# A change to a kernel

A Trainium2 kernel in raw Bass. Each change is traced through the code before it is run; then its result is given, and at the end why.

## The inputs

From the reference program:

~~~python
kernel_name = 'mk_adaln_ffn_d2_seqx_r8_b1fe20'
~~~

The reference program's inputs, by name, type and shape:

~~~text
x: float32 [8, 128, 512]
itok_B_3_7: int32 [8]
itok_B_1_7: int32 [8]
L0_cond_weight: float32 [8, 512, 512]
L0_ffn_weight: float32 [512, 512]
L0_ffn_bias: float32 [512]
L0_ffn_lora_A: float32 [3, 16, 512]
L0_ffn_lora_B: float32 [3, 512, 16]
L0_ffn_lora_start_indices: int32 [4]
L1_cond_weight: float32 [512, 512]
L1_cond_bias: float32 [512]
L1_cond_lora_a_weights: float32 [8, 16, 512]
L1_cond_lora_b_weights: float32 [8, 512, 16]
L1_cond_scaling_factors: float32 [8]
L1_ffn_W: float32 [512, 512]
L1_ffn_b: float32 [512]
L1_ffn_A: float32 [512, 32]
L1_ffn_Bmat: float32 [32, 512]
L1_ffn_LiMEs: float32 [8, 32]
~~~

## The kernel

This version passes the check below. Parts that the changes do not touch are left out, as marked.

~~~python
from contextlib import ExitStack
import concourse.bass as bass
from concourse import mybir
F32 = mybir.dt.float32
F32R = mybir.dt.float32r
I32 = mybir.dt.int32
ALU = mybir.AluOpType
ACT = mybir.ActivationFunctionType
AX = mybir.AxisListType
P = 128
EPS = 1e-6
GAMMA = 0.5
SOFT_TOPK_TEMP = 0.5
ALPHA = 16.0
NB, S, D = 8, 128, 512
C = D // P
NP = NB // 2
NL0, NL1, RANK = 3, 8, 16
K1 = NB * RANK
R, NE = 32, 8
NS = R + 2 * NE
SCALING = ALPHA / R
IDS = NB + 1 + NL0 + 1
EARLY = {"small": C * NS, "b1c": C, "b2c": C, "b3": 1, "ids": IDS}
AL = {"a_t": C * P, "l_t": NE}
LATE = {"bias": D, "bm": D, "lr": R}
G = 4
K2 = 2 * RANK
REST = slice(4 * RANK, 6 * RANK)
def width(pack):
    return sum(pack.values())
def place(pack, name):
    at = 0
    for n, w in pack.items():
        if n == name:
            return slice(at, at + w)
        at += w
def build(nc, x, W0, W1, W23, g0, g1, scale, early, al, late, b0_rows, be_rows, out):
    ctx = ExitStack()
    with ctx:
        def sb(name, shape, dt=F32):
            return ctx.enter_context(nc.sbuf_tensor(name, shape, dt))
        def sem(name):
            return ctx.enter_context(nc.semaphore(name))
        RING = 3
        w_in = sb("w_in", [P, RING, C * D])
        w_hi = sb("w_hi", [P, 2, C, D], F32R)
        w_lo = sb("w_lo", [P, 2, C, D], F32R)
        w1_hi = sb("w1_hi", [P, C, D], F32R)
        w1_lo = sb("w1_lo", [P, C, D], F32R)
# ... lines 51 to 62 left out
        b0 = sb("b0", [P, NP, D], F32R)
        be = sb("be", [P, NP, D + NS], F32R)
# ... lines 65 to 101 left out
        rows1 = x_in[:, NP - 1].rearrange("p c s -> p (c s)")
        rows0 = x_in[:, NP - 2].rearrange("p c s -> p (c s)")
        ae_rows = c0_row[0:2 * NS, 1]
        def flat(ap):
            return ap.rearrange("p c s -> p (c s)")
        b1_hi = flat(c0_hi[:, 1, 0:2]).rearrange("p (c k) -> p c k", k=K1)
        b1_lo = flat(c0_hi[:, 1, 2:4]).rearrange("p (c k) -> p c k", k=K1)
        b0_parts = flat(c0_lo[:, 1]).rearrange("p (t d) -> p t d", t=2)
# ... lines 110 to 121 left out
        lg, lgd, mx, sub, ex, prob, gate, wgt, tot = (
            free[1][:, NB * (P + place(spots, n).start):NB * (P + place(spots, n).stop)]
            .rearrange("p (b e) -> p b e", b=4 if n == "tot" else NB) for n in spots)
        zp_hi = flat(c0_hi[:, 1, 0:1]).rearrange("p (b r) -> p b r", b=NB)
        z_parts = c0_hi[:, 0].rearrange("p c s -> p (c s)").rearrange("p (b s) -> p b s", b=NB)
        out_sb = free[2].rearrange("p (n d) -> p n d", d=D)
        bank = [ctx.enter_context(nc.psum_tensor(f"bank{n}", [P, D], F32)) for n in range(8)]
        w23_landed = [sem(f"w23_landed{c}") for c in range(C)]
        w2_0_landed = sem("w2_0_landed")
        w_landed = [[sem(f"w_landed{b}_{h}") for h in range(2)] for b in range(NB)]
        w1_landed = [sem(f"w1_landed{h}") for h in range(2)]
        x_landed = [sem(f"x_landed{i}") for i in range(NP)]
        early_landed, al_landed = sem("early_landed"), sem("al_landed")
        g0_landed, g1_landed, s_landed = sem("g0_landed"), sem("g1_landed"), sem("s_landed")
        b0_stored, be_stored, w3_landed = sem("b0_stored"), sem("be_stored"), sem("w3_landed")
        b0_landed, be_landed = sem("b0_landed"), sem("be_landed")
        late_landed = sem("late_landed")
        out_stored = [sem(f"out_stored{n}") for n in range(4)]
        ident_zero, ident_done, iota_done = sem("ident_zero"), sem("ident_done"), sem("iota_done")
        warm_done, ones_r_done = sem("warm_done"), sem("ones_r_done")
        rows_step, rows_done = sem("rows_step"), sem("rows_done")
        bw_step, bw_hi_done, bw_lo_done = sem("bw_step"), sem("bw_hi_done"), sem("bw_lo_done")
        ones_done, ldiag_step = sem("ones_done"), sem("ldiag_step")
        ident_r_done, bm_hi_done, bm_done = sem("ident_r_done"), sem("bm_hi_done"), sem("bm_done")
        id_step, adapters_done, block_done = sem("id_step"), sem("adapters_done"), sem("block_done")
        a0_ready, a0_hi_done, a0_done = sem("a0_ready"), sem("a0_hi_done"), sem("a0_done")
        b0_hi_done, b0_done = sem("b0_hi_done"), sem("b0_done")
        a1_ready, a1_hi_done, a1_done = sem("a1_ready"), sem("a1_hi_done"), sem("a1_done")
        b1_ready, b1_hi_done, b1_lo_done = sem("b1_ready"), sem("b1_hi_done"), sem("b1_lo_done")
        b2_hi_done, b2_lo_done = sem("b2_hi_done"), sem("b2_lo_done")
        w2_hi0_done, w2_hi_done, w2_lo_done = sem("w2_hi0_done"), sem("w2_hi_done"), sem("w2_lo_done")
# ... lines 153 to 178 left out
        out_ready, out_done = sem("out_ready"), sem("out_done")
        def chunk(ap, c):
            return ap[:, P * c:P * (c + 1)]
        def tok(ap, b):
            return ap[..., S * (b % 2):S * (b % 2 + 1)]
        def columns(step):
            return slice(0, D) if step < NB - 1 else slice(D // 2 * (step - NB + 1), D // 2 * (step - NB + 2))
        def f32(ap):
            return ap.bitcast(F32)
        def w23_in(c, which):
            at = 2 * D * (c % 2) + D * which
            return w_in[:, c // 2, at:at + D]
        order = [0, 1, 2, "w1"] + list(range(3, NB))
        def w_slot(b):
            n = order.index(b)
            return (n + 2) % RING
        def raw(b, h):
            half = C * D // 2
            return w_in[:, w_slot(b), half * h:half * (h + 1)].rearrange("p (c d) -> p c d", d=D)
        def part(ap, h):
            return ap[:, 2 * h:2 * h + 2]
        w3_slot, W3_AFTER = (len(order) + 2) % RING, order[len(order) - 3]
        w3_again = w_in[:, w3_slot].rearrange("p (c d) -> p c d", d=D)
        def pairs(ap):
            return ap.rearrange("p (n k) -> p n k", k=K2)
        engines = ctx.enter_context(nc.Block())
        @engines.sync
        def _(sp):
            def load_x(i):
                sp.dma_start(flat(x_in[:, i]), x[i]).then_inc(x_landed[i], 16)
            def load_w23(c):
                at = 2 * D * (c % 2)
                sp.dma_start(w_in[:, c // 2, at:at + 2 * D], W23[c]).then_inc(w23_landed[c], 16)
            sp.dma_start(w_in[:, 0, D:2 * D], W23[0][:, D:2 * D]).then_inc(w23_landed[0], 16)
            load_w23(1)
            load_w23(2)
# ... lines 215 to 217 left out
            slot, half = w_slot("w1"), C * D // 2
            sp.wait_ge(w_landed[2][1], 16)
            sp.wait_ge(w_hi_done, 2)
            sp.wait_ge(w_lo_done, 2)
            for h in range(2):
                sp.dma_start(w_in[:, slot, half * h:half * (h + 1)],
                             W1[:, half * h:half * (h + 1)]).then_inc(w1_landed[h], 16)
            def spread(parts, rows, stored):
                src = f32(parts[:, 0]).unsqueeze(1).to_broadcast([P, G - 1, parts.shape[-1]])
                sp.dma_start(rows[0:G - 1].rearrange("g p d -> p g d"), src).then_inc(stored, 16)
                sp.dma_start(rows[G - 1], f32(parts[:, 1])).then_inc(stored, 16)
            def gathered(rows):
                return rows.rearrange("g (k i) d -> (g k) (i d)", i=NP)
            sp.wait_ge(b0_hi_done, 1)
            sp.wait_ge(b0_done, 1)
            spread(b0_parts, b0_rows, b0_stored)
            sp.wait_ge(b0_stored, 32)
            sp.dma_start(f32(flat(b0[:])), gathered(b0_rows)).then_inc(b0_landed, 16)
            sp.wait_ge(a0_ready, 1)
            sp.wait_ge(w_landed[3][1], 16)
            load_x(2)
            sp.wait_ge(a1_ready, 1)
            load_x(3)
            sp.wait_ge(be_hi_done, 1)
            sp.wait_ge(be_done, 1)
            sp.wait_ge(bes_hi_done, 1)
            sp.wait_ge(bes_done, 1)
            spread(be_parts, be_rows, be_stored)
            sp.wait_ge(be_stored, 32)
            sp.dma_start(f32(flat(be[:])), gathered(be_rows)).then_inc(be_landed, 16)
            sp.wait_ge(al_ready, 1)
            sp.dma_start(late_t[:], late).then_inc(late_landed, 16)
            sp.wait_ge(w_hi_done, 2 * W3_AFTER + 2)
            sp.wait_ge(w_lo_done, 2 * W3_AFTER + 2)
            sp.dma_start(w3_again, W23.rearrange("c p n -> p c n")[:, :, D:]).then_inc(w3_landed, 16)
            for step in range(NB + 1):
                b, at = min(step, NB - 1), columns(step)
                sp.wait_ge(out_done, step + 1)
                sp.dma_start(out[b][:, at], out_sb[:, b % 4, at]).then_inc(out_stored[b % 4], 16)
            for n in range(4):
                sp.wait_ge(out_stored[n], 32 if n < 3 else 48)
        @engines.gpsimd
        def _(pool):
            def load_w(b):
                slot = w_slot(b)
                n = order.index(b)
                if n == 1:
                    pool.wait_ge(w2_lo_done, 2)
                    pool.wait_ge(w3_lo_done, 2)
                elif n == 2:
                    pool.wait_ge(w2_lo_done, 4)
                    pool.wait_ge(w3_lo_done, 4)
                elif n >= 3 and order[n - 3] == "w1":
                    pool.wait_ge(w1_hi_done, 2)
                    pool.wait_ge(w1_lo_done, 2)
                elif n >= 3:
                    pool.wait_ge(w_hi_done, 2 * order[n - 3] + 2)
                    pool.wait_ge(w_lo_done, 2 * order[n - 3] + 2)
                half = C * D // 2
                for h in range(2):
                    row = bass.IndirectOffsetOnAxis(ap=rows_i[:, h, b:b + 1], axis=0)
                    nc.gpsimd.indirect_dma_start(w_in[:, slot, half * h:half * (h + 1)], None, W0,
                                                 row).then_inc(w_landed[b][h], 16)
            nc.gpsimd.iota(rows_i[:], [[1, 2], [0, NB]], base=0, channel_multiplier=2)
            nc.gpsimd.iota(part_i[:], [[0, 5]], base=0, channel_multiplier=1).then_inc(iota_done, 1)
            nc.gpsimd.memset(ident[:], 0.0).then_inc(ident_zero, 1)
            pool.wait_ge(ident_zero, 1)
            nc.gpsimd.affine_select(out=ident[:], in_=ident[:], compare_op=ALU.not_equal, fill=1.0, base=0,
                                    pattern=[[-1, P]], channel_multiplier=1).then_inc(ident_done, 1)
            nc.gpsimd.memset(ones_f[:], 1.0).then_inc(ones_done, 1)
            pool.wait_ge(rows_done, 1)
            load_w(0)
            pool.wait_ge(adapters_done, 1)
            row1 = bass.IndirectOffsetOnAxis(ap=adapter_i[:, 1:2], axis=0)
            nc.gpsimd.indirect_dma_start(rows1, None, g1, row1).then_inc(g1_landed, 16)
            load_w(1)
            pool.wait_ge(adapters_done, 2)
            row0 = bass.IndirectOffsetOnAxis(ap=adapter_i[:, 0:1], axis=0)
            nc.gpsimd.indirect_dma_start(rows0, None, g0, row0).then_inc(g0_landed, 16)
            nc.gpsimd.indirect_dma_start(s_c[:], None, scale, row1).then_inc(s_landed, 16)
            load_w(2)
            pool.wait_ge(b0_stored, 32)
            for b in range(3, NB):
                load_w(b)
            pool.wait_ge(late_landed, 16)
            nc.gpsimd.affine_select(out=l_diag[:], in_=l_rep.unsqueeze(1).to_broadcast([NB * NE, NB, R]),
                                    compare_op=ALU.is_ge, fill=0.0, base=0, pattern=[[-NE, NB], [0, R]],
                                    channel_multiplier=1).then_inc(ldiag_step, 1)
            pool.wait_ge(ldiag_step, 1)
            nc.gpsimd.affine_select(out=l_diag[:], in_=l_diag[:], compare_op=ALU.is_ge, fill=0.0,
                                    base=NE - 1, pattern=[[NE, NB], [0, R]],
                                    channel_multiplier=-1).then_inc(ldiag_step, 1)
        @engines.scalar
        def _(act):
            def x_high(i):
                act.wait_ge(x_landed[i], 16)
                nc.scalar.copy(x_hi[:, i], x_in[:, i]).then_inc(x_hi_done, 1)
            def w_high(b, half=range(2)):
                for h in half:
                    if b >= 2 and h == 0:
                        act.wait_ge(c0_ready, b - 1)
                    elif b == 1 and h == 0:
                        act.wait_ge(ae_ready, 1)
                    act.wait_ge(w_landed[b][h], 16)
                    nc.scalar.copy(part(w_hi[:, b % 2], h), raw(b, h)).then_inc(w_hi_done, 1)
            def w1_high(half):
                act.wait_ge(be_ready, 1)
                for h in half:
                    act.wait_ge(w1_landed[h], 16)
                    nc.scalar.copy(part(w1_hi[:], h), raw("w1", h)).then_inc(w1_hi_done, 1)
            def m_high(m):
                act.wait_ge(m_ready, m + 1)
                nc.scalar.copy(m_hi[:, m], bank[m][:]).then_inc(m_hi_done, 1)
            def low0_high(i):
                act.wait_ge(block_done, 1)
                act.wait_ge(low0_ready, i + 1)
                if i >= 1:
                    act.wait_ge(y_ready, 2 * i)
                for j in range(2):
                    at = slice(S * j, S * (j + 1))
                    last = nc.scalar.activation(low0[:, at], bank[6][:, at], ACT.Copy, scale=block[:, j:j + 1])
                last.then_inc(low0_hi_done, 1)
            def low1_high(i):
                act.wait_ge(low1_ready, i + 1)
                if i == 0:
                    act.wait_ge(be_stored, 32)
                for j in range(2):
                    last = nc.scalar.activation(low1[:, 2 * i + j], bank[7][:, S * j:S * (j + 1)], ACT.Copy,
                                                scale=block[:, j:j + 1])
                last.then_inc(low1_hi_done, 1)
            def adapters_high(t, ps):
                return nc.scalar.copy(t[:, :, 1:], pairs(ps).unsqueeze(2).to_broadcast([P, C * NP, G - 1, K2]))
            def save_c0(b):
                if b == 1:
                    act.wait_ge(aet_ready, 1)
                if b >= 2:
                    act.wait_ge(c0t_ready, b - 1)
                act.wait_ge(c0_ready, b + 1)
                nc.scalar.copy(c0_row[:, b % 2], bank[b % 2][:]).then_inc(c0_saved, 1)
            def c0_high(b):
                if b >= 4:
                    act.wait_ge(y_ready, 2 * (b // 2 - 1))
                act.wait_ge(c0t_ready, b + 1)
                nc.scalar.copy(tok(c0_hi[:, (b // 2) % 2], b),
                               bank[2 + b % 2][:].rearrange("p (c s) -> p c s", s=S)).then_inc(c0t_hi_done, 1)
            def x1_high(i, h):
                act.wait_ge(x1_summed, 2 * i + h + 1)
                nc.scalar.copy(part(x_hi[:, i], h), part(x_in[:, i], h)).then_inc(x1_hi_done, 1)
            act.dma_start(w_in[:, 0, 0:D], W23[0][:, 0:D]).then_inc(w2_0_landed, 16)
            act.dma_start(early_t[:], early).then_inc(early_landed, 16)
            act.dma_start(late_t[0:R, 0:width(AL)], al).then_inc(al_landed, 16)
            for c in range(C):
                act.wait_ge(w23_landed[c], 16)
# ... lines 371 to 384 left out
            for m in range(C):
                m_high(m)
            act.wait_ge(b1_ready, 1)
            nc.scalar.copy(flat(b1_hi), bank[7][:]).then_inc(b1_hi_done, 1)
            act.wait_ge(g0_landed, 16)
            nc.scalar.copy(b0_parts[:, 0], rows0[:, D:2 * D]).then_inc(b0_hi_done, 1)
            act.wait_ge(ae_ready, 1)
            nc.scalar.copy(ae_rows, bank[5][0:2 * NS, :]).then_inc(ae_saved, 1)
# ... lines 393 to 396 left out
            act.wait_ge(s_landed, 16)
            nc.scalar.activation(be_parts[:, 0, 0:D], bank[4][:], ACT.Copy, scale=s_c[:]).then_inc(be_hi_done, 1)
            save_c0(1)
            c0_high(0)
            act.wait_ge(a0_ready, 1)
            adapters_high(a0, bank[6][:]).then_inc(a0_hi_done, 1)
            w1_high((0,))
# ... lines 404 to 406 left out
            act.wait_ge(smalls_ready, 1)
            nc.scalar.activation(bes_f[:], bank[7][:, 0:NS], ACT.Copy, scale=s_c[:]).then_inc(bes_saved, 1)
            low0_high(0)
            w_high(3)
            act.wait_ge(a1_ready, 1)
            adapters_high(a1, bank[5][:]).then_inc(a1_hi_done, 1)
            x_high(2)
# ... lines 414 to 450 left out
            act.wait_ge(gate_in, 1)
            nc.scalar.activation(gate[:], gate[:], ACT.Exp, scale=-1.0 / SOFT_TOPK_TEMP).then_inc(gate_exp, 1)
            act.wait_ge(zp_hi_done, 1)
            hi2 = f32(zp_hi[:]).unsqueeze(2).to_broadcast([P, NB, 2, R])
# ... lines 455 to 460 left out
        def _(dve):
            def x_low(i):
                dve.wait_ge(x_hi_done, i + 1)
                nc.vector.tensor_tensor(x_lo[:, i], x_in[:, i], f32(x_hi[:, i]), ALU.subtract).then_inc(x_lo_done, 1)
            def w_low(b, half=range(2)):
                for h in half:
                    if b >= 2 and h == 0:
                        dve.wait_ge(c0_ready, b - 1)
                    elif b == 1 and h == 0:
                        dve.wait_ge(ae_ready, 1)
                    dve.wait_ge(w_hi_done, 2 * b + h + 1)
                    nc.vector.tensor_tensor(part(w_lo[:, b % 2], h), raw(b, h), f32(part(w_hi[:, b % 2], h)),
                                            ALU.subtract).then_inc(w_lo_done, 1)
            def c0_low(b):
                if b >= 4:
                    dve.wait_ge(y_ready, 2 * (b // 2 - 1))
                dve.wait_ge(c0t_hi_done, b + 1)
                nc.vector.tensor_tensor(tok(c0_lo[:, (b // 2) % 2], b),
                                        bank[2 + b % 2][:].rearrange("p (c s) -> p c s", s=S),
                                        f32(tok(c0_hi[:, (b // 2) % 2], b)), ALU.subtract).then_inc(c0t_lo_done, 1)
            def low0_low(i):
                if i >= 1:
                    dve.wait_ge(y_ready, 2 * i)
                dve.wait_ge(low0_hi_done, i + 1)
                for j in range(2):
                    at = slice(S * j, S * (j + 1))
                    last = nc.vector.scalar_tensor_tensor(low0[REST, at], bank[6][REST, at],
                                                          block[REST, j:j + 1], f32(low0[REST, at]),
                                                          ALU.mult, ALU.subtract)
                last.then_inc(low0_lo_done, 1)
            def low1_low(i):
                dve.wait_ge(low1_hi_done, i + 1)
                for j in range(2):
                    b = 2 * i + j
                    last = nc.vector.scalar_tensor_tensor(low1[REST, b], bank[7][REST, S * j:S * (j + 1)],
                                                          block[REST, j:j + 1], f32(low1[REST, b]),
                                                          ALU.mult, ALU.subtract)
                last.then_inc(low1_lo_done, 1)
            def small_saved(i):
                dve.wait_ge(zt_ready, i + 1)
                nc.vector.tensor_scalar(z_t[:, 2 * S * i:2 * S * (i + 1)],
                                        bank[ZT_BANK[i]][0:2 * NS, 0:2 * S],
                                        bias_small[:, 0:1], None, ALU.add).then_inc(zt_saved, 1)
            def m_low(m):
                dve.wait_ge(m_hi_done, m + 1)
                nc.vector.tensor_tensor(m_lo[:, m], bank[m][:], f32(m_hi[:, m]),
                                        ALU.subtract).then_inc(m_lo_done, 1)
            def x1_low(i, h):
                dve.wait_ge(x1_hi_done, 2 * i + h + 1)
                nc.vector.tensor_tensor(part(x_lo[:, i], h), part(x_in[:, i], h), f32(part(x_hi[:, i], h)),
                                        ALU.subtract).then_inc(x1_lo_done, 1)
            def x1_sum(i, h):
                dve.wait_ge(y_ready, 2 * i + h + 1)
                for m in (2 * h, 2 * h + 1):
                    y = bank[4 + h][:, 2 * S * (m % 2):2 * S * (m % 2 + 1)]
                    last = nc.vector.scalar_tensor_tensor(x_in[:, i, m], y, bias1_c[:, m:m + 1], x_in[:, i, m],
                                                          ALU.add, ALU.add)
                last.then_inc(x1_summed, 1)
            steps = [0]
            def step(ins):
                steps[0] += 1
                ins.then_inc(id_step, 1)
            def w0_rows():
                dve.wait_ge(iota_done, 1)
                dve.wait_ge(early_landed, 16)
                id0_i = ids_i[:, 0:NB].unsqueeze(1).to_broadcast([P, 2, NB])
                nc.vector.scalar_tensor_tensor(rows_i[:], id0_i, float(2 * P), rows_i[:], ALU.mult,
                                               ALU.add).then_inc(rows_done, 1)
            def adapter_rows():
                def bits(at, shift, mask):
                    step(nc.vector.tensor_scalar(part_i[:, at:at + 1], part_i[:, 0:1], shift, mask,
                                                 ALU.logical_shift_right, ALU.bitwise_and))
                bits(1, 0, NP - 1)
                bits(2, 2, RANK - 1)
                bits(3, 6, 1)
                bits(4, 4, 1)
                step(nc.vector.tensor_copy(ids_f[:], ids_i[:, NB:]))
                dve.wait_ge(id_step, steps[0])
                step(nc.vector.tensor_copy(part_f[:], part_i[:]))
                dve.wait_ge(id_step, steps[0])
                pair, rank, second, stacked = (part_f[:, n:n + 1] for n in (1, 2, 3, 4))
                step(nc.vector.scalar_tensor_tensor(count[:, 0:1], pair, 2.0, second, ALU.mult, ALU.add))
                step(nc.vector.tensor_scalar(block[:, 0:1], stacked, 0.0, None, ALU.is_equal))
                nc.vector.tensor_scalar(block[:, 1:2], stacked, 1.0, None, ALU.is_equal).then_inc(block_done, 1)
                nc.vector.scalar_tensor_tensor(adapter_i[:, 1:2], ids_f[:, 0:1], float(RANK), rank,
                                               ALU.mult, ALU.add).then_inc(adapters_done, 1)
                dve.wait_ge(id_step, steps[0])
                step(nc.vector.tensor_scalar(started[:], ids_f[:, 1:], count[:, 0:1], None, ALU.is_le))
                dve.wait_ge(id_step, steps[0])
                step(nc.vector.tensor_reduce(count[:, 1:2], started[:], AX.X, ALU.add))
                dve.wait_ge(id_step, steps[0])
                step(nc.vector.tensor_scalar(count[:, 2:3], count[:, 1:2], -1.0, 0.0, ALU.add, ALU.max))
                dve.wait_ge(id_step, steps[0])
                nc.vector.scalar_tensor_tensor(adapter_i[:, 0:1], count[:, 2:3], float(RANK), rank,
                                               ALU.mult, ALU.add).then_inc(adapters_done, 1)
                dve.wait_ge(block_done, 1)
            nc.vector.memset(warm[:], 0.0).then_inc(warm_done, 1)
            for c in range(C):
# ... lines 559 to 562 left out
                nc.vector.tensor_tensor(w1_lo[:, c], w23_in(c, 1), f32(w1_hi[:, c]),
                                        ALU.subtract).then_inc(w3_lo_done, 1)
                dve.wait_ge(w2_hi_done if c else w2_hi0_done, c or 1)
                nc.vector.tensor_tensor(w_lo[:, 1, c], w23_in(c, 0), f32(w_hi[:, 1, c]),
                                        ALU.subtract).then_inc(w2_lo_done, 1)
# ... lines 568 to 584 left out
            dve.wait_ge(b1_hi_done, 1)
            nc.vector.tensor_tensor(flat(b1_lo), bank[7][:], f32(flat(b1_hi)), ALU.subtract).then_inc(b1_lo_done, 1)
            dve.wait_ge(b0_hi_done, 1)
            nc.vector.tensor_tensor(b0_parts[:, 1], rows0[:, D:2 * D], f32(b0_parts[:, 0]),
# ... lines 589 to 657 left out
            low1_low(NP - 2)
            dve.wait_ge(w3_landed, 16)
            dve.wait_ge(c0t_ready, NB - 1)
            dve.wait_ge(late_landed, 16)
# ... lines 662 to 668 left out
            def small_sum(h):
                dve.wait_ge(zr_ready, h + 1)
                ps = bank[ZR_BANK[h]][:, 0:4 * 2 * NS].rearrange("p (b n) -> p b n", n=2 * NS)
                nc.vector.tensor_copy(zr[:, 4 * h:4 * h + 4], ps[:, :, 0:NS]).then_inc(zr_step, 1)
                dve.wait_ge(zr_step, h + 1)
                nc.vector.tensor_tensor(zr[:, 4 * h:4 * h + 4], ps[:, :, NS:2 * NS], zr[:, 4 * h:4 * h + 4],
                                        ALU.add).then_inc(zr_done, 1)
# ... lines 676 to 685 left out
            nc.vector.tensor_reduce(top[:], zr[:, :, R:NS].rearrange("p b (g e) -> p g b e", g=2), AX.XY, ALU.max,
                                    apply_absolute_value=True).then_inc(top_done, 1)
            dve.wait_ge(topt_ready, 1)
            nc.vector.tensor_reduce(r2[:, 0:1], bank[4][0:2, 0:S].rearrange("p (n two) -> p n two", two=2)[:, :, 1],
                                    AX.X, ALU.max).then_inc(r_step, 1)
            dve.wait_ge(r_step, 1)
            nc.vector.tensor_scalar(r2[:, 1:2], r2[:, 0:1], EPS, None, ALU.max).then_inc(r_step, 1)
            dve.wait_ge(r_step, 2)
            nc.vector.reciprocal(r2[:, 0:1], r2[:, 1:2]).then_inc(r_step, 1)
# ... lines 695 to 698 left out
            dve.wait_ge(lg_step, 1)
            nc.vector.tensor_scalar(lgd[:], zr[:, :, R + NE:NS], r_b[:, 1:2], None, ALU.mult).then_inc(lg_step, 1)
            dve.wait_ge(lg_step, 2)
            nc.vector.scalar_tensor_tensor(lg[:], zr[:, :, R:R + NE], r_b[:, 0:1], lgd[:], ALU.mult,
                                           ALU.add).then_inc(lg_step, 1)
            dve.wait_ge(lg_step, 3)
            for b in range(NB):
                last = nc.vector.max(mx[:, b], lg[:, b])
            last.then_inc(lg_step, 1)
            dve.wait_ge(lg_step, 4)
            nc.vector.tensor_tensor(sub[:, :, 0:NE], lg[:], mx[:, :, 0:1].to_broadcast([P, NB, NE]), ALU.subtract)
# ... lines 710 to 721 left out
            dve.wait_ge(gate_exp, 1)
            nc.vector.tensor_scalar(gate[:], gate[:], 1.0, None, ALU.add).then_inc(prob_step, 1)
            dve.wait_ge(prob_step, 4)
            nc.vector.reciprocal(gate[:], gate[:]).then_inc(prob_step, 1)
# ... lines 726 to 729 left out
            dve.wait_ge(prob_step, 7)
            nc.vector.tensor_scalar(tot[:, 3], tot[:, 2], 1e-9, None, ALU.add).then_inc(prob_step, 1)
            dve.wait_ge(prob_step, 8)
            nc.vector.reciprocal(tot[:, 0], tot[:, 3]).then_inc(prob_step, 1)
# ... lines 734 to 758 left out
        def _(pe):
            mm = nc.tensor.matmul
            def product(o, parts, start=True, stop=True):
                for n, (st, mv) in enumerate(parts):
                    ins = mm(o, st, mv, start=start and n == 0, stop=stop and n == len(parts) - 1)
                return ins
            def three(hi, lo, mhi, mlo):
                return [(hi, mhi), (hi, mlo), (lo, mhi)]
            def wide(o, at, parts):
                for n, (st, mv) in enumerate(parts):
                    ins = mm(o[:, at:at + mv.shape[-1]], st, mv, start=n == 0, stop=n == len(parts) - 1)
                return ins
            def layer_a(b):
                i = b // 2
                if b >= 2:
                    pe.wait_ge(c0_saved, b - 1)
                else:
                    pe.wait_ge(m_lo_done, b + 1)
                pe.wait_ge(x_hi_done, i + 1)
                pe.wait_ge(x_lo_done, i + 1)
                for h in range(2):
                    pe.wait_ge(w_hi_done, 2 * b + h + 1)
                    pe.wait_ge(w_lo_done, 2 * b + h + 1)
                    parts = []
                    for c in (2 * h, 2 * h + 1):
                        parts += three(tok(x_hi[:, i, c], b), tok(x_lo[:, i, c], b), w_hi[:, b % 2, c], w_lo[:, b % 2, c])
                    last = product(bank[b % 2][:], parts, start=h == 0, stop=h == 1)
                last.then_inc(c0_ready, 1)
            def turn_c0(b):
                pe.wait_ge(c0_saved, b + 1)
                if b >= 2:
                    pe.wait_ge(c0t_lo_done, b - 1)
                elif b == 1:
                    pe.wait_ge(m_lo_done, C)
                else:
                    pe.wait_ge(ae_summed, 1)
                for c in range(C):
                    last = nc.tensor.transpose(bank[2 + b % 2][:, S * c:S * (c + 1)], chunk(c0_row[:, b % 2], c),
                                               ident[:])
                last.then_inc(c0t_ready, 1)
            def low_rank(o, adapters, i, hi, lo):
                parts = []
                for c in range(C):
                    st = adapters[:, NP * c + i].rearrange("p g k -> p (g k)")
                    parts += [(st, hi[:, c]), (st, lo[:, c])]
                return product(o, parts)
            def layer_low0(i):
                pe.wait_ge(c0t_lo_done, 2 * i + 2)
                if i >= 1:
                    pe.wait_ge(low0_lo_done, i)
                else:
                    pe.wait_ge(a0_hi_done, 1)
                    pe.wait_ge(a0_done, 1)
                low_rank(bank[6][:, 0:2 * S], a0, i, c0_hi[:, i % 2], c0_lo[:, i % 2]).then_inc(low0_ready, 1)
            def layer_b(i, h):
                if i >= 1:
                    pe.wait_ge(x1_summed, 2 * (i - 1) + h + 1)
                elif h == 0:
                    pe.wait_ge(w1_hi_done, 2)
                    pe.wait_ge(w1_lo_done, 2)
                    pe.wait_ge(be_hi_done, 1)
                    pe.wait_ge(be_done, 1)
                    pe.wait_ge(b0_landed, 16)
                else:
                    pe.wait_ge(a1_hi_done, 1)
                    pe.wait_ge(a1_done, 1)
                for m in (2 * h, 2 * h + 1):
                    o = bank[4 + h][:, 2 * S * (m % 2):2 * S * (m % 2 + 1)]
                    parts = []
                    for c in range(C):
                        parts += three(chunk(w1_hi[:, c], m), chunk(w1_lo[:, c], m),
                                       c0_hi[:, i % 2, c], c0_lo[:, i % 2, c])
                    product(o, parts, stop=False)
                    pe.wait_ge(low0_lo_done, i + 1)
                    last = product(o, [(chunk(b0[:, i], m), low0[:])], start=False)
                last.then_inc(y_ready, 1)
            def layer_low1(i):
                pe.wait_ge(x1_lo_done, 2 * i + 2)
                if i >= 1:
                    pe.wait_ge(low1_lo_done, i)
                else:
                    pe.wait_ge(a1_done, 1)
                    pe.wait_ge(bes_summed, 1)
                    pe.wait_ge(bsm_step, 1)
                low_rank(bank[7][:, 0:2 * S], a1, i, x_hi[:, i], x_lo[:, i]).then_inc(low1_ready, 1)
            def turn_rows(o, rows, by_pair):
                for c in range(C):
                    to = chunk(o[:], c)
                    last = nc.tensor.transpose(to.rearrange("p (i k) -> p k i", k=K2) if by_pair else to, chunk(rows, c),
                                               ident[:])
                return last
            def m_chunk(c):
                pe.wait_ge(w2_hi_done if c else w2_hi0_done, c or 1)
                pe.wait_ge(w3_hi_done, c + 1)
                for m in range(C):
                    mm(bank[m][:], chunk(w_hi[:, 1, c], m), w1_hi[:, c], start=c == 0, stop=False)
                pe.wait_ge(w3_lo_done, c + 1)
                for m in range(C):
                    mm(bank[m][:], chunk(w_hi[:, 1, c], m), w1_lo[:, c], start=False, stop=False)
                pe.wait_ge(w2_lo_done, c + 1)
                for m in range(C):
                    mm(bank[m][:], chunk(w_lo[:, 1, c], m), w1_hi[:, c], start=False, stop=False)
            pe.wait_ge(warm_done, 1)
            for _ in range(9):
                mm(bank[5][:], warm[:], warm[:].unsqueeze(1).to_broadcast([P, C, P]), start=True, stop=True)
            for c in range(C - 1):
                m_chunk(c)
            pe.wait_ge(al_landed, 16)
            for c in range(C):
                last = mm(bank[4][:, NE * c:NE * (c + 1)], a_t[:, c], l_t, start=True, stop=True)
            last.then_inc(al_ready, 1)
            m_chunk(C - 1)
            pe.wait_ge(ident_r_done, 1)
            for m in range(C):
                mm(chunk(bank[m][:], m), ident_r[:], ident_r[:], start=False, stop=True).then_inc(m_ready, 1)
            pe.wait_ge(small_lo_done, 1)
            parts = []
            for c in range(C):
                parts += [(small_parts[:, c], w_hi[:, 1, c]), (small_parts[:, c], w_lo[:, 1, c])]
            product(bank[5][0:2 * NS, :], parts).then_inc(ae_ready, 1)
            pe.wait_ge(g1_landed, 16)
            pe.wait_ge(ident_done, 1)
            turn_rows(bank[7], rows1[:, D:2 * D], False).then_inc(b1_ready, 1)
            layer_a(0)
            pe.wait_ge(b1_hi_done, 1)
            pe.wait_ge(b1_lo_done, 1)
            parts = []
            for c in range(C):
                parts += three(b1_hi[:, c], b1_lo[:, c], w1_hi[:, c], w1_lo[:, c])
            pe.wait_ge(small_done, 1)
            product(bank[4][:], parts).then_inc(be_ready, 1)
            pe.wait_ge(ae_saved, 1)
            pe.wait_ge(m_lo_done, 3)
            for c in range(C):
                last = nc.tensor.transpose(bank[2][:, 2 * NS * c:2 * NS * (c + 1)], chunk(ae_rows, c),
                                           ident[0:2 * NS, 0:2 * NS])
            last.then_inc(aet_ready, 1)
            pe.wait_ge(g0_landed, 16)
            turn_rows(bank[6], rows0[:, 0:D], True).then_inc(a0_ready, 1)
            layer_a(1)
            turn_c0(0)
            for i in range(1, NP):
                layer_a(2 * i)
                if i == 1:
                    turn_c0(1)
                    pe.wait_ge(b2_lo_done, 1)
                    parts = []
                    for c in range(C):
                        parts += [(b1_hi[:, c], small_parts[:, c]), (b1_lo[:, c], small_parts[:, c, 0:NS])]
                    wide(bank[7], 0, parts)
                    product(bank[7][0:2 * NS, 2 * NS:2 * NS + 2],
                            [(small_parts[:, c], b2_parts[:, c]) for c in range(C)]).then_inc(smalls_ready, 1)
                    turn_rows(bank[5], rows1[:, 0:D], True).then_inc(a1_ready, 1)
                layer_low0(i - 1)
                if i >= 2:
                    layer_low1(i - 2)
                layer_b(i - 1, 0)
                turn_c0(2 * i)
                layer_a(2 * i + 1)
                layer_b(i - 1, 1)
                turn_c0(2 * i + 1)
            def small_outputs(i):
                parts = []
                for c in range(C):
                    parts += [(ae[:, c], x_hi[:, i, c]), (ae[:, c], x_lo[:, i, c])]
                o = bank[ZT_BANK[i]][:, 0:2 * S]
                product(o[0:2 * NS], parts[:-1], stop=False)
                pe.wait_ge(low1_lo_done, i + 1)
                mm(o[0:NS], be[:, i, D:], low1[:, 2 * i:2 * i + 2].rearrange("p b s -> p (b s)"), start=False, stop=False)
                product(o[0:2 * NS], parts[-1:], start=False).then_inc(zt_ready, 1)
            def turn_small(i):
                pe.wait_ge(zt_saved, i + 1)
                for b in (2 * i, 2 * i + 1):
                    at = 2 * NS * (b % 4)
                    last = nc.tensor.transpose(bank[ZR_BANK[b // 4]][:, at:at + 2 * NS], z_t[:, S * b:S * (b + 1)],
                                               ident[0:2 * NS, 0:2 * NS])
                if i % 2 == 1:
                    last.then_inc(zr_ready, 1)
            def second_layer(b, chunks=range(C), step=None):
                i = b // 2
                o, at = OUT_BANK[b if step is None else step], columns(b if step is None else step)
                parts = []
                for c in chunks:
                    parts += three(tok(x_hi[:, i, c], b), tok(x_lo[:, i, c], b), m_hi[:, c, at], m_lo[:, c, at])
                if C - 1 in chunks:
                    parts += [(low1[:, b], be[:, i, at])]
                product(bank[o][:, at], parts, start=0 in chunks, stop=False)
            def routed(b, step=None):
                o, at = OUT_BANK[b if step is None else step], columns(b if step is None else step)
                product(bank[o][:, at], [(z_parts[:, b], bm_parts[:, at])], start=False).then_inc(out_ready, 1)
            pe.wait_ge(ae_hi_done, 1)
            pe.wait_ge(ae_done, 1)
            pe.wait_ge(be_landed, 16)
            pe.wait_ge(c0_saved, NB)
            small_outputs(0)
            small_outputs(1)
            layer_low0(NP - 1)
            layer_low1(NP - 2)
            layer_b(NP - 1, 0)
            layer_b(NP - 1, 1)
            pe.wait_ge(x1_summed, 2 * NP - 1)
            small_outputs(2)
            pe.wait_ge(low0_lo_done, NP)
            turn_small(0)
            turn_small(1)
# ... lines 964 to 978 left out
            pe.wait_ge(top_done, 1)
            nc.tensor.transpose(bank[4][0:2, 0:S], top[:], ident[:]).then_inc(topt_ready, 1)
            second_layer(1, range(3, C))
            pe.wait_ge(r_done, 1)
            pe.wait_ge(ones_done, 1)
            mm(bank[4][:, S:S + 2], ones_f[0:2], r2d[:], start=True, stop=True).then_inc(rb_ready, 1)
            second_layer(2)
            second_layer(3)
# ... lines 987 to 993 left out
            mm(bank[4][:, 256:256 + NB * R], w_tok, l_diag[:].rearrange("k b r -> k (b r)"), start=True,
               stop=True).then_inc(pm_ready, 1)
            second_layer(4, range(1, C))
            pe.wait_ge(zs_hi_done, 1)
            pe.wait_ge(zs_lo_done, 1)
            for b in range(NB):
                last = nc.tensor.transpose(bank[4 + b // 4][:, S * (b % 4):S * (b % 4 + 1)],
                                           zs[:, b].rearrange("p g r -> p (g r)"), ident[:])
                if b % 4 == 3:
                    last.then_inc(zst_ready, 1)
            second_layer(5)
            pe.wait_ge(zst_saved, 2)
# ... lines 1006 to 1012 left out
ZT_BANK = [0, 1, 4, 5]
ZR_BANK = [6, 2]
OUT_BANK = [0, 1, 3, 2, 7, 6, 0, 1, 3]
def kernel(**inputs):
# ... lines 1017 to 1020 left out
    def turned(w):
        t = np.swapaxes(w, -1, -2)
        t = t.reshape(*t.shape[:-2], C, P, t.shape[-1])
        return np.moveaxis(t, -3, -2)
    def packed(pack, rows, **arrays):
        a = np.zeros((rows, width(pack)), np.float32)
        for name, t in arrays.items():
            t = t.reshape(t.shape[0], -1)
            at = place(pack, name)
            a[0:t.shape[0], at.start:at.start + t.shape[1]] = t
        return a
    A, W3 = v["L1_ffn_A"], v["L1_ffn_W"]
    small = np.zeros((P, C, NS), np.float32)
    small[:, :, 0:R] = turned(A.T)
    small[:, :, R:R + NE] = turned(W3[0:NE])
    b3 = np.zeros((P, 1), np.float32)
    b3[R:R + NE, 0] = v["L1_ffn_b"][0:NE]
    bias = np.zeros((P, D), np.float32)
    bias[0] = v["L1_ffn_b"]
    def table(a, b):
        return np.concatenate([a, np.swapaxes(b, 1, 2)], axis=2).reshape(-1, 2 * D)
    g0 = np.concatenate([np.zeros((RANK, 2 * D), np.float32), table(v["L0_ffn_lora_A"], v["L0_ffn_lora_B"])])
    by_rank = np.broadcast_to(v["itok_B_1_7"].reshape(NP, 2).T[:, None, :], (2, RANK, NP))
    ids = np.concatenate([np.broadcast_to(v["itok_B_3_7"], (P, NB)), by_rank.reshape(P, 1),
                          np.broadcast_to(v["L0_ffn_lora_start_indices"], (P, NL0 + 1))], axis=1).astype(np.int32)
    arrays = {
        "x": turned(v["x"].reshape(NP, 2 * S, D)).reshape(NP, P, C * 2 * S),
        "W0": turned(v["L0_cond_weight"]).reshape(-1, C * D // 2),
        "W1": turned(v["L0_ffn_weight"]).reshape(P, C * D),
        "W23": np.concatenate([v["L1_cond_weight"].reshape(C, P, D), turned(W3).transpose(1, 0, 2)], axis=2),
        "g0": g0,
        "g1": table(v["L1_cond_lora_a_weights"], v["L1_cond_lora_b_weights"]),
        "scale": np.repeat(v["L1_cond_scaling_factors"], RANK).reshape(-1, 1),
        "early": packed(EARLY, P, small=small, b1c=v["L0_ffn_bias"].reshape(C, P).T, b2c=v["L1_cond_bias"].reshape(C, P).T, b3=b3,
                        ids=np.ascontiguousarray(ids).view(np.float32)),
        "al": packed(AL, R, a_t=A.T, l_t=v["L1_ffn_LiMEs"].T),
        "late": packed(LATE, P, bias=bias, bm=np.concatenate([v["L1_ffn_Bmat"]] * 4), lr=np.concatenate([v["L1_ffn_LiMEs"]] * NB)),
    }
    nc = bacc.Bacc("TRN2", target_bir_lowering=False, num_devices=1)
    sent, args = {}, []
    for name, a in arrays.items():
        sent["in_" + name] = np.ascontiguousarray(a)
        args.append(nc.dram_tensor("in_" + name, a.shape, mybir.dt.from_np(a.dtype), kind="ExternalInput").ap())
    args.append(nc.dram_tensor("b0_rows", (G, K1, D), F32, kind="Internal").ap())
    args.append(nc.dram_tensor("be_rows", (G, K1, D + NS), F32, kind="Internal").ap())
    args.append(nc.dram_tensor("out_dram", (NB, S, D), F32, kind="ExternalOutput").ap())
    build(nc, *args)
    r = run_bass_kernel_spmd(nc, [sent], core_ids=[0])
    return r.results[0]["out_dram"]
~~~

## The check

Each version is built for the chip and then run in the instruction-level simulator with its race detector on. The run must end, and the outputs must be finite and agree with the reference within bounds. A version can fail by a data race, a semaphore race, a deadlock, NaN or inf, wrong values, a read of memory that it has not written, or a refusal by the build. The simulator fills memory that was never written with NaN and refuses most reads of bytes that still belong to an earlier tile.

## Change 1, to the kernel above

~~~diff
--- before.py
+++ after.py
@@ -35,7 +35,7 @@
         if n == name:
             return slice(at, at + w)
         at += w
-def build(nc, x, W0, W1, W23, g0, g1, scale, early, al, late, b0_rows, be_rows, out):
+def build(nc, x, W0, W1, W23, g0, g1, scale, early, al, late, be_rows, out):
     ctx = ExitStack()
     with ctx:
         def sb(name, shape, dt=F32):
@@ -133,8 +133,8 @@
         x_landed = [sem(f"x_landed{i}") for i in range(NP)]
         early_landed, al_landed = sem("early_landed"), sem("al_landed")
         g0_landed, g1_landed, s_landed = sem("g0_landed"), sem("g1_landed"), sem("s_landed")
-        b0_stored, be_stored, w3_landed = sem("b0_stored"), sem("be_stored"), sem("w3_landed")
-        b0_landed, be_landed = sem("b0_landed"), sem("be_landed")
+        be_stored, w3_landed = sem("be_stored"), sem("w3_landed")
+        b0_landed, be_landed = [sem(f"b0_landed{i}") for i in range(NP)], sem("be_landed")
         late_landed = sem("late_landed")
         out_stored = [sem(f"out_stored{n}") for n in range(4)]
         ident_zero, ident_done, iota_done = sem("ident_zero"), sem("ident_done"), sem("iota_done")
@@ -227,12 +227,13 @@
                 sp.dma_start(rows[0:G - 1].rearrange("g p d -> p g d"), src).then_inc(stored, 16)
                 sp.dma_start(rows[G - 1], f32(parts[:, 1])).then_inc(stored, 16)
             def gathered(rows):
-                return rows.rearrange("g (k i) d -> (g k) (i d)", i=NP)
+                return rows.rearrange("g (i k) d -> g k i d", i=NP)
             sp.wait_ge(b0_hi_done, 1)
             sp.wait_ge(b0_done, 1)
-            spread(b0_parts, b0_rows, b0_stored)
-            sp.wait_ge(b0_stored, 32)
-            sp.dma_start(f32(flat(b0[:])), gathered(b0_rows)).then_inc(b0_landed, 16)
+            for i in range(NP):
+                for g in range(G):
+                    sp.dma_start(f32(b0[K2 * g:K2 * (g + 1), i]),
+                                 f32(b0_parts[K2 * i:K2 * (i + 1), 0 if g < G - 1 else 1])).then_inc(b0_landed[i], 16)
             sp.wait_ge(a0_ready, 1)
             sp.wait_ge(w_landed[3][1], 16)
             load_x(2)
@@ -244,7 +245,8 @@
             sp.wait_ge(bes_done, 1)
             spread(be_parts, be_rows, be_stored)
             sp.wait_ge(be_stored, 32)
-            sp.dma_start(f32(flat(be[:])), gathered(be_rows)).then_inc(be_landed, 16)
+            for g in range(G):
+                sp.dma_start(f32(be[K2 * g:K2 * (g + 1)]), gathered(be_rows)[g]).then_inc(be_landed, 16)
             sp.wait_ge(al_ready, 1)
             sp.dma_start(late_t[:], late).then_inc(late_landed, 16)
             sp.wait_ge(w_hi_done, 2 * W3_AFTER + 2)
@@ -296,7 +298,7 @@
             nc.gpsimd.indirect_dma_start(rows0, None, g0, row0).then_inc(g0_landed, 16)
             nc.gpsimd.indirect_dma_start(s_c[:], None, scale, row1).then_inc(s_landed, 16)
             load_w(2)
-            pool.wait_ge(b0_stored, 32)
+            pool.wait_ge(b0_landed[1], 16 * G)
             for b in range(3, NB):
                 load_w(b)
             pool.wait_ge(late_landed, 16)
@@ -530,9 +532,9 @@
                 def bits(at, shift, mask):
                     step(nc.vector.tensor_scalar(part_i[:, at:at + 1], part_i[:, 0:1], shift, mask,
                                                  ALU.logical_shift_right, ALU.bitwise_and))
-                bits(1, 0, NP - 1)
-                bits(2, 2, RANK - 1)
-                bits(3, 6, 1)
+                bits(1, 5, NP - 1)
+                bits(2, 0, RANK - 1)
+                bits(3, 4, 1)
                 bits(4, 4, 1)
                 step(nc.vector.tensor_copy(ids_f[:], ids_i[:, NB:]))
                 dve.wait_ge(id_step, steps[0])
@@ -818,10 +820,11 @@
                     pe.wait_ge(w1_lo_done, 2)
                     pe.wait_ge(be_hi_done, 1)
                     pe.wait_ge(be_done, 1)
-                    pe.wait_ge(b0_landed, 16)
                 else:
                     pe.wait_ge(a1_hi_done, 1)
                     pe.wait_ge(a1_done, 1)
+                if h == 0:
+                    pe.wait_ge(b0_landed[i], 16 * G)
                 for m in (2 * h, 2 * h + 1):
                     o = bank[4 + h][:, 2 * S * (m % 2):2 * S * (m % 2 + 1)]
                     parts = []
@@ -841,10 +844,10 @@
                     pe.wait_ge(bes_summed, 1)
                     pe.wait_ge(bsm_step, 1)
                 low_rank(bank[7][:, 0:2 * S], a1, i, x_hi[:, i], x_lo[:, i]).then_inc(low1_ready, 1)
-            def turn_rows(o, rows, by_pair):
+            def turn_rows(o, rows):
                 for c in range(C):
                     to = chunk(o[:], c)
-                    last = nc.tensor.transpose(to.rearrange("p (i k) -> p k i", k=K2) if by_pair else to, chunk(rows, c),
+                    last = nc.tensor.transpose(to, chunk(rows, c),
                                                ident[:])
                 return last
             def m_chunk(c):
@@ -878,7 +881,7 @@
             product(bank[5][0:2 * NS, :], parts).then_inc(ae_ready, 1)
             pe.wait_ge(g1_landed, 16)
             pe.wait_ge(ident_done, 1)
-            turn_rows(bank[7], rows1[:, D:2 * D], False).then_inc(b1_ready, 1)
+            turn_rows(bank[7], rows1[:, D:2 * D]).then_inc(b1_ready, 1)
             layer_a(0)
             pe.wait_ge(b1_hi_done, 1)
             pe.wait_ge(b1_lo_done, 1)
@@ -894,7 +897,7 @@
                                            ident[0:2 * NS, 0:2 * NS])
             last.then_inc(aet_ready, 1)
             pe.wait_ge(g0_landed, 16)
-            turn_rows(bank[6], rows0[:, 0:D], True).then_inc(a0_ready, 1)
+            turn_rows(bank[6], rows0[:, 0:D]).then_inc(a0_ready, 1)
             layer_a(1)
             turn_c0(0)
             for i in range(1, NP):
@@ -908,7 +911,7 @@
                     wide(bank[7], 0, parts)
                     product(bank[7][0:2 * NS, 2 * NS:2 * NS + 2],
                             [(small_parts[:, c], b2_parts[:, c]) for c in range(C)]).then_inc(smalls_ready, 1)
-                    turn_rows(bank[5], rows1[:, 0:D], True).then_inc(a1_ready, 1)
+                    turn_rows(bank[5], rows1[:, 0:D]).then_inc(a1_ready, 1)
                 layer_low0(i - 1)
                 if i >= 2:
                     layer_low1(i - 2)
@@ -948,7 +951,7 @@
                 product(bank[o][:, at], [(z_parts[:, b], bm_parts[:, at])], start=False).then_inc(out_ready, 1)
             pe.wait_ge(ae_hi_done, 1)
             pe.wait_ge(ae_done, 1)
-            pe.wait_ge(be_landed, 16)
+            pe.wait_ge(be_landed, 16 * G)
             pe.wait_ge(c0_saved, NB)
             small_outputs(0)
             small_outputs(1)
@@ -1040,7 +1043,7 @@
     def table(a, b):
         return np.concatenate([a, np.swapaxes(b, 1, 2)], axis=2).reshape(-1, 2 * D)
     g0 = np.concatenate([np.zeros((RANK, 2 * D), np.float32), table(v["L0_ffn_lora_A"], v["L0_ffn_lora_B"])])
-    by_rank = np.broadcast_to(v["itok_B_1_7"].reshape(NP, 2).T[:, None, :], (2, RANK, NP))
+    by_rank = np.repeat(v["itok_B_1_7"], RANK)
     ids = np.concatenate([np.broadcast_to(v["itok_B_3_7"], (P, NB)), by_rank.reshape(P, 1),
                           np.broadcast_to(v["L0_ffn_lora_start_indices"], (P, NL0 + 1))], axis=1).astype(np.int32)
     arrays = {
@@ -1061,7 +1064,6 @@
     for name, a in arrays.items():
         sent["in_" + name] = np.ascontiguousarray(a)
         args.append(nc.dram_tensor("in_" + name, a.shape, mybir.dt.from_np(a.dtype), kind="ExternalInput").ap())
-    args.append(nc.dram_tensor("b0_rows", (G, K1, D), F32, kind="Internal").ap())
     args.append(nc.dram_tensor("be_rows", (G, K1, D + NS), F32, kind="Internal").ap())
     args.append(nc.dram_tensor("out_dram", (NB, S, D), F32, kind="ExternalOutput").ap())
     build(nc, *args)
~~~

### Trace

1. The diff in order.
 - `build` and the caller lose `b0_rows`; semaphore `b0_stored` goes; `b0_landed` becomes a list of four.
 - `gathered` maps rows as `(i k)` instead of `(k i)`, with result `g k i d`.
 - SP: the `b0` spread and gather become 16 DMAs from `b0_parts` straight to `b0`, four on each `b0_landed[i]`. The `be` gather becomes four DMAs on `be_landed`.
 - Pool: the wait before `load_w(3)` is now `b0_landed[1]` at 64.
 - DVE: `bits(1..3)` use shifts 5, 0, 4.
 - PE: `layer_b(i, 0)` waits `b0_landed[i]` at 64; `turn_rows` loses the permutation (banks 6, 5); `be_landed` is awaited at 64.
 - Host: `by_rank` is `np.repeat(itok, RANK)`.

2. Row order. New pair = (p >> 5) & 3, rank = p & 15, second = (p >> 4) & 1. For p = 0: pair 0, rank 0, second 0. For p = 53: pair 1, second 1, rank 5. For p = 127: pair 3, second 1, rank 15. `count[:, 0:1]` = 2·pair + second gives 0, 3, 7, which equals p // 16. The host value at p is `itok[p // 16]`, so both adapter indices use the same token block. `block` still takes (p >> 4) & 1, correct for stacked rows 32g + 16·second + rank. The indices agree.

3. Does the transposed adapter layout fit its consumer? `turn_rows` writes column P·c + p with p = 32i + k. `pairs` splits by 32, so n = 4c + i, and `low_rank` picks `adapters[:, NP * c + i]`. This matches without the permutation. The `b1` transpose had none before. `be_parts` rows follow p, and `s_c` is gathered by `row1`, also by p. All consistent.

4. New DMA shapes. `b0[K2 * g:K2 * (g + 1), i]` is [32, 512]; the source `b0_parts[K2 * i:K2 * (i + 1), t]` is [32, 512]. For i = 0, g = 0: source partitions 0 to 31, destination 0 to 31. For i = 2, g = 1: source 64 to 95, destination 32 to 63. For i = 3, g = 3: source 96 to 127, part 1, destination 96 to 127. Groups 0 to 2 are hi and group 3 is lo, as `spread` made them. Both sides are fp32 views, so an SP DMA does no cast, and partitions are in dim 0 only. For `be`, `gathered(be_rows)[g]` is [32, 4, 560], the same as `be[32g:32g+32]`. Legal shapes.

5. Semaphore counts. Each `b0_landed[i]` receives 4·16 = 64 and is awaited only at 64; `be_landed` likewise. No partial value is awaited, so different increments cannot meet one wait. The semaphore total grows by two; the total cannot be formed from the printed lines (partly left out: kernel).

6. Could the pool wait close a cycle? SP waits `w_landed[2][1]` before its W1 loads and then reaches the b0 DMAs. `load_w(2)` is issued before Pool waits. `b0_hi_done` and `b0_done` need `g0`, also issued earlier. Nothing in those DMAs needs `load_w(3)`, so no cycle appears.

7. Readers of `b0`. `layer_b(0, 0)` waits `b0_landed[0]`, `layer_b(1, 0)` `[1]`, `layer_b(3, 0)` `[3]`; the h = 1 calls follow on PE. Every read is after its writes.

8. Who reuses the source? `b0_parts = flat(c0_lo[:, 1])` viewed as t = 2, d = 512, so the parts fill C·2S = 1024 words on all 128 partitions. `c0_low(b)` writes `tok(c0_lo[:, (b // 2) % 2], b)`. For b = 0 and 1 that is index 0. For b = 2 it is index 1, tokens 0 to 127 of each of four chunks, on all partitions; b = 3 takes the other half. Both parts are overwritten, so the DMA reads must be over by then.

9. What ordered this before? `c0_low(2)` waits `c0t_hi_done` at 3. That follows `c0_high(2)`, which waits `c0t_ready` at 3, from `turn_c0(2)`. PE issues `turn_c0(2)` after `layer_b(0, 0)`, which waited for the old `b0_landed`. That DMA was issued after `b0_stored` reached 32, so every read of `b0_parts` was complete.

10. The same chain now, per i. For i = 0, `layer_b(0, 0)` waits `b0_landed[0]` at 64: closed. For i = 1, Pool waits `b0_landed[1]` at 64 before `load_w(3)`; ACT runs `w_high(3)` right after `low0_high(0)`. `turn_c0(2)` needs `layer_b(0, 0)`, which needs `low0_lo_done` at 1, hence `low0_high(0)`; so `c0_high(2)` cannot be before it and must be among the later ACT lines. i = 1 is closed through W3.

11. For i = 2 and 3, the printed waits on `b0_landed[2]` and `[3]` are in `layer_b(2, 0)` and `layer_b(3, 0)` only. `layer_b(2, 0)` follows `layer_low0(2)` and `layer_low0(1)`, and the latter needs `c0t_lo_done` at 4, meaning `c0_low(2)` and `c0_low(3)` have already written. These waits are too late. Could a left-out line wait? Left-out lines are unchanged and would name the old single `b0_landed` or the deleted `b0_stored`; neither works after this diff, so the ordering cannot come from there by those names.

12. Does SP order rescue it? `load_x(2)` is issued after the 16 DMAs and `x_high(2)` waits for it on ACT ahead of `c0_high(2)`. The Trainium skill's DMA page says completion is not FIFO per issuing engine, and the ordering an author has is a DMA's own completion semaphore. It also says the increment is strongly ordered behind earlier writes of the same SDMA engine, so with all 16 engines the chip might well be safe. That is an effect of engine spread and is not a wait on these DMAs' semaphores. The passing code's separate `out_stored[n]` and `x_landed[i]` hint that queue order is not counted as completion order.

13. The `be` side: `spread(be_parts, ...)` is still followed by `be_stored` at 32 and the ACT wait for `low1_high(0)`, so its sources keep their protection. `x_in[:, 2]` (`rows0`) is reloaded after `b0_hi_done`, `b0_done` and `a0_ready`: closed.

14. Weighing. Indices, shapes, counts and progress hold. One fault remains: eight DMAs reading `b0_parts` partitions 64 to 127 (i = 2, 3) against DVE's `c0_low(2)` and `c0_low(3)` writing `c0_lo[:, 1]`, with no semaphore wait between. By time the reads probably end well before, so values would be right, but a detector that goes by ordering should report it. The forecast is a data race; the doubt is whether `x_landed[2]`, behind them on the same queue, is taken as order.

Verdict before the run: it fails with a data race (chance of passing: 23 in 100).

### Result

The version passed the check. It also gave the right result on a Trainium2 chip.

## Why change 1 passed

A near version failed with a semaphore race:

~~~text
SemaphoreRace: Pool (I-170) waits for semaphore $134 b0_landed >= 128, which can be met by SP (I-65) (incremented it to 16), SP (I-66) (incremented it to 32), SP (I-67) (incremented it to 48), SP (I-68) (incremented it to 64), SP (I-69) (incremented it to 80), SP (I-70) (incremented it to 96), SP (I-71) (incremented it to 112), SP (I-72) (incremented it to 128) and also by SP (I-69) (incremented it to 80), SP (I-70) (incremented it to 96), SP (I-71) (incremented it to 112), SP (I-72) (incremented it to 128), SP (I-73) (incremented it to 144), SP (I-74) (incremented it to 160), SP (I-75) (incremented it to 176), SP (I-76) (incremented it to 192): on hardware the wait may pass after either.
~~~

From that version to this one:

~~~diff
--- before.py
+++ after.py
@@ -135,5 +135,5 @@
         g0_landed, g1_landed, s_landed = sem("g0_landed"), sem("g1_landed"), sem("s_landed")
         be_stored, w3_landed = sem("be_stored"), sem("w3_landed")
-        b0_landed, be_landed = sem("b0_landed"), sem("be_landed")
+        b0_landed, be_landed = [sem(f"b0_landed{i}") for i in range(NP)], sem("be_landed")
         late_landed = sem("late_landed")
         out_stored = [sem(f"out_stored{n}") for n in range(4)]
@@ -234,5 +234,5 @@
                 for g in range(G):
                     sp.dma_start(f32(b0[K2 * g:K2 * (g + 1), i]),
-                                 f32(b0_parts[K2 * i:K2 * (i + 1), 0 if g < G - 1 else 1])).then_inc(b0_landed, 16)
+                                 f32(b0_parts[K2 * i:K2 * (i + 1), 0 if g < G - 1 else 1])).then_inc(b0_landed[i], 16)
             sp.wait_ge(a0_ready, 1)
             sp.wait_ge(w_landed[3][1], 16)
@@ -299,5 +299,5 @@
             nc.gpsimd.indirect_dma_start(s_c[:], None, scale, row1).then_inc(s_landed, 16)
             load_w(2)
-            pool.wait_ge(b0_landed, 16 * NP * G // 2)
+            pool.wait_ge(b0_landed[1], 16 * G)
             for b in range(3, NB):
                 load_w(b)
@@ -821,8 +821,9 @@
                     pe.wait_ge(be_hi_done, 1)
                     pe.wait_ge(be_done, 1)
-                    pe.wait_ge(b0_landed, 16 * NP * G)
                 else:
                     pe.wait_ge(a1_hi_done, 1)
                     pe.wait_ge(a1_done, 1)
+                if h == 0:
+                    pe.wait_ge(b0_landed[i], 16 * G)
                 for m in (2 * h, 2 * h + 1):
                     o = bank[4 + h][:, 2 * S * (m % 2):2 * S * (m % 2 + 1)]
~~~

Two places could break.

The first is counting. In the near version all 16 `b0` DMAs raised one semaphore to 256, and Pool waited at `16 * NP * G // 2` = 128. The message says 128 can be met by I-65 to I-72 (pairs 0 and 1) or by a set with I-73 to I-76 (pair 2). The rule is in the message, and the DMA page agrees: DMAs in flight on one semaphore can fill each other's count. Now `b0_landed[i]` gets 4 · 16 = 64 in all, and both `pool.wait_ge(b0_landed[1], 16 * G)` and `pe.wait_ge(b0_landed[i], 16 * G)` ask for the full total.

The second is reuse of `b0_parts` by `c0_low(2)`. The near version's PE wait at 256 covered every pair there; now pairs 2 and 3 are awaited only later. The likely closer is `load_x(2)`, issued after all 16 DMAs. ACT's `x_high(2)` waits `x_landed[2]` at 16 before `c0_high(2)`, which `c0_low(2)` follows. By the DMA page, 32- and 128-partition copies both use 16 engines, and a later completion on an engine's queue means earlier descriptors have finished reading. Only reads need protection. The simulator pass agrees but names no edge; the chip run gave the right result.

The trace in hindsight. The forecast was wrong at step 12. It found the closing chain, `load_x(2)` then `x_high(2)` ahead of `c0_high(2)`, and dismissed it as "an effect of engine spread". It assumed that only a DMA's own semaphore could order its source reads. The caution it cited concerns a later DMA on fewer engines, or data that must have been written. Here `x_in[:, 2]` has 128 partitions and each `b0_parts` slice has 32, so both take k = 16, and the hazard is a write after a read. The same page guarantees that earlier reads are finished when a later descriptor of the same queue on the same engine completes.

Step 11 placed the waits on pairs 2 and 3 correctly, but a late wait did not prove a race. Step 14 called this a remaining fault while leaving that very doubt open. Step 5 did close the semaphore count that broke the near version, and step 10 had already shown that `c0_high(2)` comes after `low0_high(0)`.

To carry over. When batches of DMAs in flight are awaited separately, give each batch its own semaphore and wait for its full total. When their source is reused, also check whether a later awaited DMA on the same queue and all the same engines already proves the reads finished; this does not prove writes landed by the read rule.
